# A change to a kernel

A Trainium2 kernel in Tile for eight cores. Each change is traced through the code before it is run; then its result is given, and at the end why.

## The inputs

From the reference program:

~~~python
kernel_name = 'mk_decoder_preln_d1_seqx_r8_3c0315'
~~~

The reference program's inputs, by name, type and shape, before any split over the cores:

~~~text
x: bfloat16 [8, 128, 512]
ctx_4096: bfloat16 [8, 128, 512]
L0_attn_W_in: bfloat16 [2048, 512]
L0_attn_conv_w: bfloat16 [1024, 4]
L0_attn_conv_b: bfloat16 [1024]
L0_attn_W_x: bfloat16 [64, 1024]
L0_attn_W_dt: bfloat16 [1024, 32]
L0_attn_b_dt: bfloat16 [1024]
L0_attn_A_log: bfloat16 [1024, 16]
L0_attn_D: bfloat16 [1024]
L0_attn_W_out: bfloat16 [512, 1024]
L0_xattn_Wq: bfloat16 [4096, 512]
L0_xattn_Wk: bfloat16 [1024, 512]
L0_xattn_Wv: bfloat16 [1024, 512]
L0_xattn_Wd: bfloat16 [512, 4096]
L0_ffn_A_w: bfloat16 [512, 512]
L0_ffn_B_w: bfloat16 [512, 512]
L0_ffn_Wq_w: bfloat16 [16, 512]
L0_ffn_keys: bfloat16 [64, 16]
~~~

## The kernel

This version passes the check below.

~~~python
from concourse import mybir
import concourse.bass as bass
from concourse.libnrt import PhysicalAddress, get_dma_mask_from_physical, logical_to_physical_core_id
from concourse.masks import make_identity
AF = mybir.ActivationFunctionType
ALU = mybir.AluOpType
AX = mybir.AxisListType
BF = mybir.dt.bfloat16
F32 = mybir.dt.float32
PSUM = bass.MemoryType.PSUM
NEG = -1.0e30
GM = 3
SC_ = 128.0 ** -0.5
T = 128
CORES = ("core_a", "core_b", "hbm")
def input_shard_spec():
    return {"x": (CORES, None, None), "ctx_4096": (CORES, None, None)}
def kernel(tc, ins, outs):
    nc = tc.nc
    with tc.tile_pool(name="const", bufs=1) as cp, tc.tile_pool(name="accp", bufs=1, space=PSUM) as accp:
        _body(tc, nc, ins, outs, cp, accp)
def pairs(ap, n):
    return ap.unsqueeze(2).to_broadcast([128, n, 64, 2])
def _body(tc, nc, ins, outs, cp, accp):
    V, S, G, PE = nc.vector, nc.scalar, nc.gpsimd, nc.tensor
    SY = nc.sync
    p1_pool = tc.tile_pool(name="phase1", bufs=1)
    p1 = p1_pool.__enter__()
    ET = mybir.EngineType
    sched = tc.manual_schedule(engines={ET.PE, ET.Activation, ET.DVE, ET.Pool})
    sched.__enter__()
    x_in = cp.tile([T, 512], BF, name="x_in")
    SY.dma_start(x_in[:], ins["x"][0])
    w_in = p1.tile([128, 4, 2048], BF, name="w_in")
    def load_win(j):
        SY.dma_start_transpose(w_in[:, :, j * 512:(j + 1) * 512], ins["L0_attn_W_in"][j * 512:(j + 1) * 512, :])
    cb8 = p1.tile([8, 128], BF, name="cb8")
    S.dma_start(cb8[:], ins["L0_attn_conv_b"].rearrange("(b p) -> b p", p=128))
    cw8 = p1.tile([8, 128, 4], BF, name="cw8")
    S.dma_start(cw8[:], ins["L0_attn_conv_w"].rearrange("(b p) k -> b p k", p=128))
    wdt = p1.tile([128, 8, 32], BF, name="wdt")
    S.dma_start(wdt[:], ins["L0_attn_W_dt"].rearrange("(p j) r -> p j r", j=8))
    load_win(0)
    load_win(1)
    al = p1.tile([128, 8, 16], BF, name="al")
    SY.dma_start(al[:], ins["L0_attn_A_log"].rearrange("(b p) n -> p b n", p=128))
    wx = p1.tile([128, 8, 64], BF, name="wx")
    SY.dma_start_transpose(wx[:], ins["L0_attn_W_x"][:, :])
    load_win(2)
    wdtT = p1.tile([33, 1024], BF, name="wdtT")
    SY.dma_start(wdtT[32:33, :], ins["L0_attn_b_dt"].rearrange("(o c) -> o c", o=1))
    dsk8 = p1.tile([8, 128], BF, name="dsk8")
    SY.dma_start(dsk8[:], ins["L0_attn_D"].rearrange("(b p) -> b p", p=128))
    load_win(3)
    wr_q = cp.tile([16, 512], BF, name="wr_q")
    keys = cp.tile([64, 16], BF, name="keys")
    ctxT = cp.tile([128, 4, T], BF, name="ctxT")
    SY.dma_start_transpose(ctxT[:], ins["ctx_4096"][0])
    wk = cp.tile([128, 4, 1024], BF, name="wk")
    SY.dma_start_transpose(wk[:], ins["L0_xattn_Wk"][:, :])
    wout = p1.tile([128, 8, 512], BF, name="wout")
    SY.dma_start_transpose(wout[:], ins["L0_attn_W_out"][:, :])
    SY.dma_start(wr_q[:], ins["L0_ffn_Wq_w"][:, :])
    SY.dma_start(keys[:], ins["L0_ffn_keys"][:, :])
    wv = cp.tile([128, 4, 1024], BF, name="wv")
    SY.dma_start_transpose(wv[:], ins["L0_xattn_Wv"][:, :])
    wqn = p1.tile([128, 4 * GM, 512], BF, name="wqn")
    SY.dma_start(wqn[:], ins["L0_xattn_Wq"][0:GM * 512, :].rearrange("(h p) d -> p h d", p=128))
    wq = cp.tile([128, 4, 4096 - GM * 512], BF, name="wq")
    nq = (4096 - GM * 512) // 2
    for i in range(2):
        SY.dma_start_transpose(wq[:, :, i * nq:(i + 1) * nq], ins["L0_xattn_Wq"][GM * 512 + i * nq:GM * 512 + (i + 1) * nq, :])
    wd = cp.tile([128, 32, 512], BF, name="wd")
    for i in range(2):
        SY.dma_start_transpose(wd[:, i * 16:(i + 1) * 16, :], ins["L0_xattn_Wd"][:, i * 2048:(i + 1) * 2048])
    aw = cp.tile([128, 4, 512], BF, name="aw")
    SY.dma_start_transpose(aw[:], ins["L0_ffn_A_w"][:, :])
    bw = cp.tile([128, 4, 512], BF, name="bw")
    SY.dma_start_transpose(bw[:], ins["L0_ffn_B_w"][:, :])
    ident = cp.tile([128, 128], BF, name="ident")
    make_identity(nc, ident[:])
    ident_b = ident[:].rearrange("p (l t) -> p l t", t=2).unsqueeze(1)
    mask = cp.tile([128, 128], BF, name="mask")
    G.memset(mask[:], 0.0)
    G.affine_select(out=mask[:], in_=mask[:], compare_op=ALU.is_ge, fill=NEG, base=0,
                    pattern=[[-1, 128]], channel_multiplier=1)
    oneh = p1.tile([8, 8, 128], BF, name="oneh")
    G.memset(oneh[:], 1.0)
    G.affine_select(out=oneh[:], in_=oneh[:], compare_op=ALU.is_equal, fill=0.0, base=0,
                    pattern=[[-1, 8], [0, 128]], channel_multiplier=1)
    wz = cp.tile([128, 512], BF, name="wz")
    V.memset(wz[:], 0.0)
    nhalf = cp.tile([128, 4], F32, name="nhalf")
    V.memset(nhalf[:], -0.5)
    onesr = cp.tile([1, 128], BF, name="onesr")
    V.memset(onesr[:], 1.0)
    xpad = p1.tile([128, 8, T + 3], BF, name="xpad")
    V.memset(xpad[:, :, 0:3], 0.0)
    tsT = cp.tile([33, T], BF, name="tsT")
    V.memset(tsT[32:33, :], 1.0)
    epsr = cp.tile([1, 1], BF, name="epsr")
    V.memset(epsr[:], (32 * 1e-6) ** 0.5)
    dA = []
    for i in range(6):
        t = p1.tile([128, 4, T], F32, name=f"dA{i}")
        V.memset(t[:, :, 0:1], 0.0)
        dA.append(t)
    def layernorm_T(srcs, dstT, psA, psB, tag, gain=1.0, scaled=True):
        st = cp.tile([T, 12], F32, name=f"st_{tag}")
        mv = cp.tile([T, 2], F32, name=f"mv_{tag}")
        ve = cp.tile([T, 1], F32, name=f"ve_{tag}")
        rs = cp.tile([T, 1], F32, name=f"rs_{tag}")
        nb = cp.tile([T, 1], F32, name=f"nb_{tag}")
        xa = cp.tile([T, 256], BF, name=f"xa_{tag}")
        xb = cp.tile([T, 256], BF, name=f"xb_{tag}")
        V.bn_stats(st[:, 0:6], srcs[0])
        V.bn_stats(st[:, 6:12], srcs[1])
        V.bn_aggr(mv[:], st[:])
        if scaled:
            V.tensor_scalar(ve[:], mv[:, 1:2], 1e-5, None, op0=ALU.add)
            G.tensor_tensor(rs[:], ve[:], nhalf[:, 0:1], op=ALU.pow)
            V.scalar_tensor_tensor(nb[:], mv[:, 0:1], -1.0, rs[:], op0=ALU.mult, op1=ALU.mult)
            S.activation(xb[:], srcs[1], AF.Identity, bias=nb[:], scale=rs[:])
            V.tensor_scalar(xa[:], srcs[0], mv[:, 0:1], rs[:], op0=ALU.subtract, op1=ALU.mult)
        else:
            V.tensor_scalar(nb[:], mv[:, 0:1], -1.0, None, op0=ALU.mult)
            S.activation(xb[:], srcs[1], AF.Identity, bias=nb[:])
            V.tensor_scalar(xa[:], srcs[0], mv[:, 0:1], None, op0=ALU.subtract)
            V.tensor_scalar(ve[:], mv[:, 1:2], 1e-5, None, op0=ALU.add)
            G.tensor_tensor(rs[:], ve[:], nhalf[:, 0:1], op=ALU.pow)
        for x_, ps in ((xa, psA), (xb, psB)):
            for k in range(2):
                PE.transpose(ps[:, k, :], x_[:, k * 128:(k + 1) * 128], ident[:])
        V.tensor_scalar(dstT[:, 0:2, :], psA[:], gain, None, op0=ALU.mult)
        S.mul(dstT[:, 2:4, :], psB[:], gain)
        return rs
    def warm(ps, n):
        for _ in range(n):
            PE.matmul(ps, wz[:, 0:128], wz[:], start=True, stop=True)
    u = p1.tile([128, 8, T], BF, name="u")
    sg = p1.tile([128, 8, T], BF, name="sg")
    uT = p1.tile([T, 8, 128], BF, name="uT")
    xnT = p1.tile([128, 4, T], BF, name="xnT")
    dB = p1.tile([T, 16, T], BF, name="dB")
    Cbc = p1.tile([128, 16, T], BF, name="Cbc")
    negA = cp.tile([128, 8, 16], F32, name="negA")
    diag_cw = p1.tile([128, 32, 128], BF, name="diag_cw")
    diag_D = p1.tile([128, 8, 128], BF, name="diag_D")
    KT = cp.tile([128, 8, T], BF, name="KT")
    VV = cp.tile([T, 8, 128], BF, name="VV")
    QK = cp.tile([128, GM, 4, 4, T], BF, name="QK")
    wrT = cp.tile([128, 4, 64], BF, name="wrT")
    th = p1.tile([128, 4, T], BF, name="th")
    dtu = p1.tile([128, 8, T], BF, name="dtu")
    bankA = accp.tile([T, 512], F32, name="bankA")
    bankB = accp.tile([T, 512], F32, name="bankB")
    acc = [bankA[:, 0:256], bankB[:, 0:256]]
    def acc_mm(lhsT, rhs, start=False, stop=False):
        for j in range(2):
            PE.matmul(acc[j], lhsT, rhs[:, j * 256:(j + 1) * 256], start=start, stop=stop, skip_group_check=True)
    dt_pool = tc.tile_pool(name="dtp", bufs=1, space=PSUM)
    dtp = dt_pool.__enter__()
    dtPs = [dtp.tile([128, 4, T], F32, name=f"dtP{j}") for j in range(2)]
    wp_pool = tc.tile_pool(name="wp", bufs=3, space=PSUM)
    wpp = wp_pool.__enter__()
    pp = ptp = wpp
    if True:
        warm(bankA[:], 8)
        for h in range(2):
            PE.matmul(dtPs[h][:], cb8[:], oneh[:, h * 4:(h + 1) * 4, :], start=True, stop=False, skip_group_check=True)
        trA = ptp.tile([128, 2, T], BF, name="trA", tag="w")
        trB = ptp.tile([128, 2, T], BF, name="trB", tag="w")
        layernorm_T([x_in[:, 0:256], x_in[:, 256:512]], xnT, trA, trB, "a")
        prs = []
        def proj(h):
            pr = pp.tile([128, 4, T], F32, name="pr", tag="w")
            for b in range(4):
                for k in range(4):
                    c = (h * 4 + b) * 128
                    PE.matmul(pr[:, b, :], w_in[:, k, c:c + 128], xnT[:, k, :], start=(k == 0), stop=(k == 3))
            prs.append(pr)
        cst = ptp.tile([128, 4, 8], BF, name="cst", tag="w")
        for k in range(4):
            PE.transpose(cst[:, k, :], cw8[:, :, k], ident[0:8, 0:8])
        cw2 = p1.tile([128, 8, 4, 2], BF, name="cw2")
        V.tensor_copy(cw2[:], cst[:].rearrange("p k b -> p b k").unsqueeze(3).to_broadcast([128, 8, 4, 2]))
        cw2f = cw2[:].rearrange("p b k t -> p (b k) t")
        proj(0)
        def diag_build(h):
            V.tensor_tensor(diag_cw[:, h * 16:(h + 1) * 16, :].rearrange("p n (l t) -> p n l t", t=2),
                            ident_b.to_broadcast([128, 16, 64, 2]), pairs(cw2f[:, h * 16:(h + 1) * 16, :], 16), op=ALU.mult)
        diag_build(0)
        S.copy(xpad[:, 0:4, 3:], prs[0][:])
        trw = ptp.tile([32, 8, 128], BF, name="trw", tag="w")
        for j in range(8):
            PE.transpose(trw[:, j, :], wdt[:, j, :], ident[:])
        proj(1)
        diag_build(1)
        V.tensor_copy(xpad[:, 4:8, 3:], prs[1][:])
        G.tensor_scalar(negA[:], al[:], 80.0, None, op0=ALU.min)
        S.activation(negA[:], negA[:], AF.Exp)
        S.preload_act_table(AF.Silu)
        G.tensor_scalar(negA[:], negA[:], -1.0, None, op0=ALU.mult)
        V.tensor_copy(wdtT[0:32, :].rearrange("r (p j) -> r j p", j=8), trw[:])
        for h in range(2):
            pc = dtPs[h]
            for b in range(4):
                bb = h * 4 + b
                for j in range(4):
                    PE.matmul(pc[:, b, :], diag_cw[:, bb * 4 + j, :], xpad[:, bb, j:j + T], start=False,
                              stop=(b == 3 and j == 3), skip_group_check=True)
            S.activation(u[:, h * 4:(h + 1) * 4, :], pc[:], AF.Silu)
        pgs = []
        def gate(h, lo=0, hi=4):
            if lo == 0:
                pgs.append(dtPs[0] if h else pp.tile([128, 4, T], F32, name="pg", tag="w"))
            pg = pgs[h]
            for b in range(lo, hi):
                for k in range(4):
                    c = 1024 + (h * 4 + b) * 128
                    PE.matmul(pg[:, b, :], w_in[:, k, c:c + 128], xnT[:, k, :], start=(k == 0), stop=(k == 3))
        gate(0, 0, 2)
        sp = ptp.tile([T, 33], F32, name="sp", tag="w")
        PE.matmul(sp[:, 32:33], onesr[:], epsr[:], start=True, stop=True)
        for b in range(8):
            PE.matmul(sp[:, 0:32], u[:, b, :], wx[:, b, 0:32], start=(b == 0), stop=(b == 7))
        s4 = cp.tile([T, 4], F32, name="s4")
        r4 = cp.tile([T, 4], F32, name="r4")
        sq = cp.tile([T, 40], BF, name="sq")
        S.activation(sq[:, 0:33], sp[:, 0:33], AF.Square, scale=32.0 ** -0.5, accum_out=s4[:, 0:1])
        G.tensor_tensor(r4[:, 0:1], s4[:, 0:1], nhalf[:, 0:1], op=ALU.pow)
        sbc = ptp.tile([T, 32], F32, name="sbc", tag="w")
        for b in range(8):
            PE.matmul(sbc[:], u[:, b, :], wx[:, b, 32:64], start=(b == 0), stop=(b == 7))
        S.activation(sq[:, 0:16], sbc[:, 0:16], AF.Square, scale=0.25, accum_out=s4[:, 1:2])
        S.activation(sq[:, 16:32], sbc[:, 16:32], AF.Square, scale=0.25, accum_out=s4[:, 2:3])
        gate(0, 2, 4)
        S.activation(sg[:, 0:4, :], pgs[0][:], AF.Silu)
        V.tensor_scalar(s4[:, 1:3], s4[:, 1:3], 1e-6, None, op0=ALU.add)
        G.tensor_tensor(r4[:, 1:3], s4[:, 1:3], nhalf[:, 1:3], op=ALU.pow)
        tsn = cp.tile([T, 32], BF, name="tsn")
        V.tensor_scalar(tsn[:], sp[:, 0:32], r4[:, 0:1], None, op0=ALU.mult)
        S.preload_act_table(AF.Softplus)
        warm(bankA[:], 2)
        trt = ptp.tile([32, T], BF, name="trt", tag="w")
        PE.transpose(trt[:], tsn[:], ident[:])
        warm(bankA[:], 1)
        V.tensor_copy(tsT[0:32, :], trt[:])
        for b in range(8):
            PE.matmul(dtPs[b // 4][:, b % 4, :], wdtT[:, b * 128:(b + 1) * 128], tsT[:], start=True, stop=True)
        Bn2 = cp.tile([T, 16, 2], BF, name="Bn2")
        V.tensor_scalar(Bn2[:], sbc[:, 0:16].unsqueeze(2).to_broadcast([T, 16, 2]), r4[:, 1:2], None, op0=ALU.mult)
        Cn = cp.tile([T, 16], BF, name="Cn")
        V.tensor_scalar(Cn[:], sbc[:, 16:32], r4[:, 2:3], None, op0=ALU.mult)
        for h in range(2):
            S.activation(dtPs[h][:], dtPs[h][:], AF.Softplus)
        S.preload_act_table(AF.Exp)
    def dbuild(h):
        (G if h else V).tensor_tensor(dB[:, h * 8:(h + 1) * 8, :].rearrange("p n (l t) -> p n l t", t=2),
                        ident_b.to_broadcast([128, 8, 64, 2]), pairs(Bn2[:, h * 8:(h + 1) * 8, :], 8), op=ALU.mult)
    pcbs = {}
    def cbc_mm(q):
        if q < 2:
            pcb = wpp.tile([128, 4, T], F32, name="pcb", tag="w")
        else:
            pcb = (bankA if q == 2 else bankB)[:].rearrange("p (n t) -> p n t", n=4)
        for n in range(4):
            PE.matmul(pcb[:, n, :], Cn[:, q * 4 + n:q * 4 + n + 1].to_broadcast([T, 128]), ident[:], start=True, stop=True)
        pcbs[q] = pcb[:] if q < 2 else pcb
    def cbc_evac(q):
        (V.tensor_copy if q < 2 else S.copy)(Cbc[:, q * 4:(q + 1) * 4, :], pcbs.pop(q))
    trus = {}
    def dtu_mul(h):
        V.tensor_tensor(dtu[:, h * 4:h * 4 + 4, :], dtPs[h][:], u[:, h * 4:h * 4 + 4, :], op=ALU.mult)
    def dtu_tr(h):
        tru = wpp.tile([128, 4, T], BF, name="tru", tag="w")
        for b in range(4):
            PE.transpose(tru[:, b, :], dtu[:, h * 4 + b, :], ident[:])
        trus[h] = tru
    def dtu_evac(h):
        (S.copy if h else V.tensor_copy)(uT[:, h * 4:h * 4 + 4, :], trus.pop(h)[:])
    with tc.tile_pool(name="yp", bufs=1, space=PSUM) as ypp, tc.tile_pool(name="hs", bufs=3) as hp:
        ybank = ypp.tile([128, 4, T], F32, name="ybank")
        ws, hhs, pds, ys = {}, {}, {}, {}
        def W(s):
            b, q = divmod(s, 4)
            w = wpp.tile([128, 4, T], F32, name="w", tag="w")
            for _ in range(1 if s < 2 or s in (16, 21, 23) or s >= 25 else 2):
                PE.matmul(w[:], uT[:, b, :], dB[:, q * 4:(q + 1) * 4, :], start=True, stop=True)
            ws[s] = w
        def E(s):
            b, q = divmod(s, 4)
            for n in range(4):
                S.activation(dA[s % 6][:, n, 1:], dtPs[b // 4][:, b % 4, 1:], AF.Exp, scale=negA[:, b, q * 4 + n:q * 4 + n + 1])
        def SC(s):
            if s % 2 == 0:
                hhs[s // 2] = hp.tile([128, 8, T], BF, name="hh")
                pds[s // 2] = hp.tile([128, 8, T], BF, name="pd")
            o = hhs[s // 2][:, (s % 2) * 4:(s % 2) * 4 + 4, :]
            V.tensor_tensor_scan(o.rearrange("p n l -> p (n l)"), dA[s % 6][:].rearrange("p n l -> p (n l)"),
                                 ws.pop(s)[:].rearrange("p n l -> p (n l)"), 0.0, ALU.mult, ALU.add)
        def PM(eng, h, lo, hi):
            c = (h % 2) * 8
            eng.tensor_tensor(pds[h][:, lo:hi, :], hhs[h][:, lo:hi, :], Cbc[:, c + lo:c + hi, :], op=ALU.mult)
        def Y(h):
            b = h // 2
            if h % 2 == 0:
                ys[b] = ybank[:, b % 4, :]
                PE.matmul(ys[b], diag_D[:, b, :], u[:, b, :], start=True, stop=False)
            for n in range(8):
                PE.matmul(ys[b], ident[:], pds[h][:, n, :], start=False, stop=(h % 2 == 1 and n == 7))
        def YG(b):
            yg = hp.tile([128, T], BF, name="yg")
            if b < 4:
                V.tensor_tensor(yg[:], ys.pop(b), sg[:, b, :], op=ALU.mult)
            else:
                V.scalar_tensor_tensor(yg[:], ys.pop(b), 0.5, sg[:, b, :], op0=ALU.mult, op1=ALU.mult)
            acc_mm(yg[:], wout[:, b, :], stop=(b == 7))
        kps = {}
        def kv_mm(j):
            kp = dtPs[0]
            if j < 2:
                for g in range(4):
                    for k in range(4):
                        c = (j * 4 + g) * 128
                        PE.matmul(kp[:, g, :], wk[:, k, c:c + 128], ctxT[:, k, :], start=(k == 0), stop=(k == 3))
            else:
                for k in range(4):
                    PE.matmul(kp[:], ctxT[:, k, :], wv[:, k, (j - 2) * 512:(j - 1) * 512], start=(k == 0), stop=(k == 3))
            kps[j] = kp
        def kv_evac(j):
            dst = KT if j < 2 else VV
            S.copy(dst[:, (j % 2) * 4:(j % 2) * 4 + 4, :], kps.pop(j)[:])
        mps = {}
        def qk_mm(m):
            mp = wpp.tile([128, 4, T], F32, name="mp", tag="w") if 7 <= m < 10 else dtPs[m % 2]
            for k in range(4):
                PE.matmul(mp[:, k, :], wqn[:, m, k * 128:(k + 1) * 128], KT[:, m // 4, :], start=True, stop=True)
            mps[m] = mp
        def qk_evac(m):
            S.mul(QK[:, m // 4, :, m % 4, :], mps.pop(m)[:], SC_)
        dbuild(0)
        dbuild(1)
        cbc_mm(0)
        cbc_mm(1)
        cbc_evac(0)
        dtu_mul(0)
        dtu_tr(0)
        cbc_mm(2)
        cbc_mm(3)
        cbc_evac(1)
        dtu_evac(0)
        W(0)
        dtu_mul(1)
        W(1)
        E(0)
        E(1)
        csd = wpp.tile([128, 8], BF, name="csd", tag="w")
        PE.transpose(csd[:], dsk8[:], ident[0:8, 0:8])
        dsk2 = cp.tile([128, 8, 2], BF, name="dsk2")
        E(2)
        E(3)
        mw = {27: (0,), 28: (1, 2), 29: (3, 4), 30: (5,), 31: (6,)}
        for s in range(32):
            if s + 2 < 32:
                W(s + 2)
            if s + 4 < 32:
                E(s + 4)
            SC(s)
            if s == 5:
                acc_mm(ident[:], x_in[:], start=True)
            if s == 0:
                V.tensor_copy(dsk2[:], csd[:].unsqueeze(2).to_broadcast([128, 8, 2]))
                G.tensor_tensor(diag_D[:].rearrange("p n (l t) -> p n l t", t=2), ident_b.to_broadcast([128, 8, 64, 2]),
                                pairs(dsk2[:], 8), op=ALU.mult)
                cbc_evac(2)
            if s == 1:
                cbc_evac(3)
            if s == 7:
                dtu_tr(1)
            if s == 9:
                dtu_evac(1)
            if s == 14:
                gate(1)
            if s == 16:
                S.activation(th[:], pgs[1][:], AF.Tanh, scale=0.5)
            if s == 18:
                V.scalar_tensor_tensor(sg[:, 4:8, :], th[:], 1.0, pgs[1][:], op0=ALU.add, op1=ALU.mult)
            if s in (19, 21, 23, 25):
                kv_mm((s - 19) // 2)
            if s in (20, 22, 24, 27):
                kv_evac((s - 20) // 2)
            if (s % 4 == 3 and 4 < s < 31) or s == 30:
                YG((s + 1) // 4 - 2 if s < 30 else 6)
            if s % 2 == 1:
                h = s // 2
                if h < 15:
                    PM(G, h, 0, 8)
                if h >= 1:
                    Y(h - 1)
            for m in mw.get(s, ()):
                qk_mm(m)
                qk_evac(m)
        PM(V, 15, 0, 4)
        PM(V, 15, 4, 8)
        Y(15)
        for m in (7, 8):
            qk_mm(m)
            qk_evac(m)
        YG(7)
        qk_mm(9)
        qk_evac(9)
        qk_mm(10)
        qk_mm(11)
    wp_pool.__exit__(None, None, None)
    p1_pool.__exit__(None, None, None)
    p2_pool = tc.tile_pool(name="phase2", bufs=1)
    p2 = p2_pool.__enter__()
    fin = [p2.tile([T, 256], BF, name=f"fin{j}") for j in range(2)]
    every = [p2.tile([T, 7, 256], BF, name=f"every{j}") for j in range(2)]
    x2T = p2.tile([128, 4, T], BF, name="x2T")
    with tc.tile_pool(name="s_p", bufs=2, space=PSUM) as spp, \
            tc.tile_pool(name="t_p", bufs=1, space=PSUM) as tpp, tc.tile_pool(name="o_p", bufs=1, space=PSUM) as oopp, \
            tc.tile_pool(name="as", bufs=3, reuse_waits="tile") as ap:
        wps = spp.tile([128, 4, T], F32, name="wps", tag="sp_")
        warm(wps[:].rearrange("p a b -> p (a b)"), 2)
        tr2a = tpp.tile([128, 2, T], BF, name="tr2a", tag="t")
        tr2b = oopp.tile([128, 2, T], BF, name="tr2b", tag="oP")
        rs2 = layernorm_T(acc, x2T, tr2a, tr2b, "b", scaled=False)
        nrs2 = p2.tile([T, 1], F32, name="nrs2")
        V.tensor_scalar(nrs2[:], rs2[:], -1.0, None, op0=ALU.mult)
        qk_evac(10)
        qk_evac(11)
        for j in range(2):
            G.memset(every[j][:].bitcast(F32), 0.0)
        cc_cm = tc.collective(replica_groups=[list(range(8))], shared_outs=[every[0][:], every[1][:]], sems=2)
        cc = cc_cm.__enter__()
        qps = {}
        qTs, sps, Ps, sms, Pns, pTs, oTs, nss, nms = {}, {}, {}, {}, {}, {}, {}, {}, {}
        def S1(g, lo=0, hi=4):
            qp = dtPs[(g + 1) % 2]
            for h in range(lo, hi):
                c = ((g - GM) * 4 + h) * 128
                for k in range(4):
                    PE.matmul(qp[:, h, :], wq[:, k, c:c + 128], x2T[:, k, :], start=(k == 0), stop=(k == 3))
            qps[g] = qp
        def QT(g):
            qTs[g] = ap.tile([128, 4, T], BF, name="qT", bufs=4)
            V.tensor_scalar(qTs[g][:], qps.pop(g)[:], SC_, None, op0=ALU.mult)
        def S2(g):
            sp_ = spp.tile([T, 4, T], F32, name="sp_", tag="sp_")
            if g < GM:
                for k in range(4):
                    PE.matmul(sp_[:].rearrange("p h k -> p (h k)"), x2T[:, k, :], QK[:, g, k].rearrange("p h k -> p (h k)"), start=(k == 0), stop=(k == 3))
                sps[g] = sp_
                return
            q = qTs.pop(g)
            for h in range(4):
                PE.matmul(sp_[:, h, :], q[:, h, :], KT[:, g, :], start=True, stop=True)
            sps[g] = sp_
        def SM(g):
            sp_ = sps.pop(g)
            nm = ap.tile([T, 4], F32, name="nm")
            ns = nss[g] = ap.tile([T, 4, T], F32, name="ns")
            nms[g] = nm
            for h in range(4):
                V.tensor_tensor_reduce(ns[:, h, :], sp_[:, h, :], mask[:], nrs2[:], 3.0e38, ALU.add, ALU.min, nm[:, h:h + 1])
        def SE(g, lo=0, hi=4):
            ns, nm = nss[g], nms[g]
            if lo == 0:
                Ps[g] = ap.tile([T, 4, T], BF, name="P")
                sms[g] = ap.tile([T, 4], F32, name="sm")
            for h in range(lo, hi):
                S.activation(Ps[g][:, h, :], ns[:, h, :], AF.Exp, bias=nm[:, h:h + 1], scale=-1.0, accum_out=sms[g][:, h:h + 1])
        def NR(g):
            rc = ap.tile([T, 4, 2], BF, name="rc")
            with nc.allow_low_precision("softmax weights are rounded to bf16"):
                V.reciprocal(rc[:], sms.pop(g)[:].unsqueeze(2).to_broadcast([T, 4, 2]))
            Pns[g] = ap.tile([T, 4, T], BF, name="Pn")
            (G if g in NRP else V).tensor_tensor(Pns[g][:].rearrange("p n (l t) -> p n l t", t=2), Ps.pop(g)[:].rearrange("p n (l t) -> p n l t", t=2),
                            pairs(rc[:], 4), op=ALU.mult)
        def S3(g):
            pTp = tpp.tile([128, 4, T], BF, name="pTp", tag="t")
            Pn = Pns.pop(g)
            for h in range(4):
                PE.transpose(pTp[:, h, :], Pn[:, h, :], ident[:])
            pTs[g] = ap.tile([128, 4, T], BF, name="pT")
            V.tensor_copy(pTs[g][:], pTp[:])
        def S4(g):
            oP = dtPs[g // 4] if g in (3, 5) else oopp.tile([128, 4, T], F32, name="oP", tag="oP")
            PE.matmul(oP[:], VV[:, g, :], pTs.pop(g)[:], start=True, stop=True)
            oTs[g] = ap.tile([128, 4, T], BF, name="oT", bufs=6)
            (V.tensor_copy if g in ODV else S.copy)(oTs[g][:], oP[:])
        def S5(g, lo=0, hi=4):
            oT = oTs[g]
            for j, h in [(j, h) for j in range(2) for h in range(lo, hi)] if g == 7 else [(j, h) for h in range(lo, hi) for j in range(2)]:
                PE.matmul(acc[j], oT[:, h, :], wd[:, g * 4 + h, j * 256:(j + 1) * 256], start=False,
                          stop=(g == 7 and h == 3), skip_group_check=True)
        rw = {}
        def router_w(j):
            if j == 0:
                rw["t"] = spp.tile([16, 64], BF, name="trk", tag="sp_")
                PE.transpose(rw["t"][:], keys[:], ident[0:64, 0:64])
            elif j == 1:
                rw["k"] = p2.tile([16, 64], BF, name="kT")
                S.copy(rw["k"][:], rw["t"][:])
            elif j == 2:
                rw["p"] = spp.tile([128, 4, 64], F32, name="pw", tag="sp_")
                for k in range(4):
                    PE.matmul(rw["p"][:, k, :], wr_q[:, k * 128:(k + 1) * 128], rw["k"][:], start=True, stop=True)
            else:
                S.mul(wrT[:], rw["p"][:], 0.5)
        ODV = (4,)
        NRP = (0, 1, 2)
        LSE = (3, 4)
        S2(0)
        S2(1)
        for i in range(8):
            if i >= 2:
                NR(i - 2)
            SM(i)
            if i not in LSE:
                SE(i)
            if 1 <= i < 6:
                QT(i + 2)
            if 1 <= i < 7:
                S2(i + 1)
            if i >= 5:
                S5(i - 5, 2, 4)
            if i >= 3:
                S4(i - 3)
            if i in LSE:
                SE(i)
            if i == 3:
                S1(6, 0, 2)
            if 4 <= i < 7:
                S5(i - 4, 0, 2)
            if i >= 2:
                S3(i - 2)
            if i + GM < 8:
                S1(i + GM, 2 * (i == 3))
        router_w(0)
        router_w(1)
        NR(6)
        S5(3)
        S5(4, 0, 2)
        S4(5)
        router_w(2)
        S3(6)
        NR(7)
        S5(4, 2, 4)
        S4(6)
        S5(5, 0, 2)
        S3(7)
        S5(5, 2, 4)
        S5(6, 0, 1)
        S4(7)
        S5(6, 1, 4)
        router_w(3)
        S5(7)
    dt_pool.__exit__(None, None, None)
    with tc.tile_pool(name="f_p", bufs=1, space=PSUM) as fp:
        x3T = p2.tile([128, 4, T], BF, name="x3T")
        tr3a = fp.tile([128, 2, T], BF, name="tr3a", tag="ta")
        tr3b = fp.tile([128, 2, T], BF, name="tr3b", tag="tb")
        zps = [fp.tile([T, 32, 8], F32, name=f"zp{j}") for j in range(2)]
        wps = fp.tile([T, 512], F32, name="wps", tag="wps")
        warm(wps[:], 5)
        rs3 = layernorm_T(acc, x3T, tr3a, tr3b, "c", gain=2.0, scaled=False)
        rp = fp.tile([T, 64], F32, name="rp", tag="rp")
        for k in range(4):
            PE.matmul(rp[:], x3T[:, k, :], wrT[:, k, :], start=(k == 0), stop=(k == 3))
        for j in range(2):
            for k in range(4):
                PE.matmul(zps[j][:].rearrange("p e r -> p (e r)"), x3T[:, k, :], aw[:, k, j * 256:(j + 1) * 256], start=(k == 0), stop=(k == 3))
        warm(wps[:], 3)
        m8 = p2.tile([T, 8], F32, name="m8")
        V.max(m8[:], rp[:])
        s1 = p2.tile([T, 64], F32, name="s1")
        V.match_replace(s1[:], m8[:], rp[:], -3.0e38)
        nmx = p2.tile([T, 1], F32, name="nmx")
        V.tensor_scalar(nmx[:], m8[:, 0:1], -1.0, rs3[:], op0=ALU.mult, op1=ALU.mult)
        ex = p2.tile([T, 64], F32, name="ex")
        S.activation(ex[:], rp[:], AF.Exp, bias=nmx[:], scale=rs3[:])
        zs = [p2.tile([T, 32, 8], BF, name=f"zs{j}") for j in range(2)]
        for j in range(2):
            S.activation(zs[j][:], zps[j][:], AF.Identity, scale=rs3[:])
        m8b = p2.tile([T, 8], F32, name="m8b")
        V.max(m8b[:], s1[:])
        s2 = p2.tile([T, 64], F32, name="s2")
        V.match_replace(s2[:], m8b[:], s1[:], -3.0e38)
        gt = p2.tile([T, 64, 2], BF, name="gt")
        den = p2.tile([T, 1], F32, name="den")
        V.scalar_tensor_tensor(gt[:], s2[:].unsqueeze(2).to_broadcast([T, 64, 2]), -3.0e38,
                               ex[:].unsqueeze(2).to_broadcast([T, 64, 2]), op0=ALU.is_le, op1=ALU.mult, accum_out=den[:])
        rd = p2.tile([T, 1], F32, name="rd")
        V.reciprocal(rd[:], den[:])
        diag_r = p2.tile([T, T], BF, name="diag_r")
        zg = p2.tile([T, 64, 8], BF, name="zg")
        zgf = zg[:].rearrange("p e r -> p (e r)")
        tr4s = [fp.tile([128, T], F32, name=f"tr4{j}", tag=t) for j, t in enumerate(("ta", "tb", "rp", "wps"))]
        zT = p2.tile([128, 4, T], BF, name="zT")
        for j in range(2):
            V.tensor_tensor(zg[:, j * 32:(j + 1) * 32, :].rearrange("p e (r t) -> p e r t", t=2),
                            zs[j][:].rearrange("p e (r t) -> p e r t", t=2),
                            gt[:, j * 32:(j + 1) * 32, :].unsqueeze(2).to_broadcast([T, 32, 4, 2]), op=ALU.mult)
            if j == 0:
                V.tensor_scalar(diag_r[:], ident[:], rd[:], 2.0, op0=ALU.mult, op1=ALU.mult)
            for k in range(2):
                c = (2 * j + k) * 128
                PE.matmul(tr4s[2 * j + k][:], zgf[:, c:c + 128], diag_r[:], start=True, stop=True)
        for k in range(4):
            (S.copy if k % 2 else V.tensor_copy)(zT[:, k, :], tr4s[k][:])
        for j in range(2):
            for k in range(4):
                PE.matmul(acc[j], zT[:, k, :], bw[:, k, j * 256:(j + 1) * 256], start=False, stop=(k == 3), skip_group_check=True)
            (S.copy if j == 0 else V.tensor_copy)(fin[j][:], acc[j])
    for arm in tc.SwitchCoreId([ET.Pool]):
        rank = arm.logical % 8
        root = logical_to_physical_core_id(arm.logical - rank, arm.node_id_4)
        to = PhysicalAddress.from_phys(root, node_id=arm.node_id_4)
        if rank:
            for j in range(2):
                cc.remote_dma(every[j][:, rank - 1, :], fin[j][:], remote_sem=cc.sems[j], pid=to.pnc, routing_id=to.rid,
                              dma_engine_mask=get_dma_mask_from_physical(arm.pa.phys, root))
        else:
            cc.wait_entry_barrier(synchronizes=[every[0][:], every[1][:]])
            n = sum(bin(get_dma_mask_from_physical(logical_to_physical_core_id(arm.logical + r, arm.node_id_4), root)).count("1")
                    for r in range(1, 8))
            for j in range(2):
                cc.wait_inc(cc.sems[j], n, acquire=[every[j][:]])
    cc_cm.__exit__(None, None, None)
    sched.__exit__(None, None, None)
    for j in range(2):
        SY.dma_start(out=outs[0][0, :, j * 256:(j + 1) * 256], in_=fin[j][:])
    for j in range(2):
        SY.dma_start(out=outs[0][1:8, :, j * 256:(j + 1) * 256].rearrange("r p f -> p r f"), in_=every[j][:])
    p2_pool.__exit__(None, None, None)
~~~

## The check

Each version is built for the chip and then run in the instruction-level simulator with its race detector on. The run must end, and the outputs must be finite and agree with the reference within bounds. A version can fail by a data race, a semaphore race, a deadlock, NaN or inf, wrong values, a read of memory that it has not written, or a refusal by the build. The simulator fills memory that was never written with NaN and refuses most reads of bytes that still belong to an earlier tile. Tile gives a tile its slot at its first write; tiles of one tag take their slots in the order in which the code first writes them, while other ready work may be reordered; a deadlock over slots is found when the kernel is built. The race detector takes semaphore waits and drains, with what follows from them, as order. Queue order serves between TensorE's matmuls and transposes, except in the row-tile case below; on another engine it does not order a compute instruction's write after an earlier compute instruction's read, whatever the distance. It also counts as data races, when nothing orders them, two engines on one PSUM bank and 32-partition quadrant, reads included; two matmuls from different row tiles of one tiling mode into one bank and quadrant; and two Pool instructions in which different Q7 cores both read or both write the same 16 partitions, the cores being counted from each operand's start partition. A wait on an engine's compute instruction covers its earlier compute instructions. Most reads of SBUF or PSUM bytes last written under another tensor's name are refused, padding included.

## Change 1, to the kernel above

~~~diff
--- before.py
+++ after.py
@@ -64,7 +64,7 @@
     SY.dma_start(keys[:], ins["L0_ffn_keys"][:, :])
     wv = cp.tile([128, 4, 1024], BF, name="wv")
     SY.dma_start_transpose(wv[:], ins["L0_xattn_Wv"][:, :])
-    wqn = p1.tile([128, 4 * GM, 512], BF, name="wqn")
+    wqn = cp.tile([128, 4 * GM, 512], BF, name="wqn")
     SY.dma_start(wqn[:], ins["L0_xattn_Wq"][0:GM * 512, :].rearrange("(h p) d -> p h d", p=128))
     wq = cp.tile([128, 4, 4096 - GM * 512], BF, name="wq")
     nq = (4096 - GM * 512) // 2
@@ -333,7 +333,7 @@
             S.copy(dst[:, (j % 2) * 4:(j % 2) * 4 + 4, :], kps.pop(j)[:])
         mps = {}
         def qk_mm(m):
-            mp = wpp.tile([128, 4, T], F32, name="mp", tag="w") if 7 <= m < 10 else dtPs[m % 2]
+            mp = wpp.tile([128, 4, T], F32, name="mp", tag="w") if 7 <= m < 9 else dtPs[m % 2]
             for k in range(4):
                 PE.matmul(mp[:, k, :], wqn[:, m, k * 128:(k + 1) * 128], KT[:, m // 4, :], start=True, stop=True)
             mps[m] = mp
@@ -360,7 +360,7 @@
         dsk2 = cp.tile([128, 8, 2], BF, name="dsk2")
         E(2)
         E(3)
-        mw = {27: (0,), 28: (1, 2), 29: (3, 4), 30: (5,), 31: (6,)}
+        mw = {27: (0,), 28: (1, 2), 29: (3, 4), 30: (5,)}
         for s in range(32):
             if s + 2 < 32:
                 W(s + 2)
@@ -404,14 +404,14 @@
         PM(V, 15, 0, 4)
         PM(V, 15, 4, 8)
         Y(15)
-        for m in (7, 8):
+        for m in (6, 7):
             qk_mm(m)
             qk_evac(m)
         YG(7)
+        qk_mm(8)
+        qk_evac(8)
         qk_mm(9)
-        qk_evac(9)
         qk_mm(10)
-        qk_mm(11)
     wp_pool.__exit__(None, None, None)
     p1_pool.__exit__(None, None, None)
     p2_pool = tc.tile_pool(name="phase2", bufs=1)
@@ -429,8 +429,8 @@
         rs2 = layernorm_T(acc, x2T, tr2a, tr2b, "b", scaled=False)
         nrs2 = p2.tile([T, 1], F32, name="nrs2")
         V.tensor_scalar(nrs2[:], rs2[:], -1.0, None, op0=ALU.mult)
+        qk_evac(9)
         qk_evac(10)
-        qk_evac(11)
         for j in range(2):
             G.memset(every[j][:].bitcast(F32), 0.0)
         cc_cm = tc.collective(replica_groups=[list(range(8))], shared_outs=[every[0][:], every[1][:]], sems=2)
@@ -514,6 +514,8 @@
         NRP = (0, 1, 2)
         LSE = (3, 4)
         S2(0)
+        qk_mm(11)
+        qk_evac(11)
         S2(1)
         for i in range(8):
             if i >= 2:
~~~

### Trace

1. The diff, hunk by hunk.
 - `wqn` moves from `p1` to `cp`: bf16 `[128, 12, 512]`, 12288 bytes per partition, now live to the end.
 - `qk_mm` takes a "w" slot only for m = 7 and 8; m = 9 goes to `dtPs[1]`.
 - `mw` loses `31: (6,)`.
 - After the loop the order is m = 6, 7 with evacuation, `YG(7)`, `qk_mm(8)`, `qk_evac(8)`, `qk_mm(9)`, `qk_mm(10)`.
 - Phase 2 evacuates 9 and 10 in place of 10 and 11.
 - `qk_mm(11)`, `qk_evac(11)` go between `S2(0)` and `S2(1)`: `wqn`, `KT`, `dtPs[1]`, `QK[:, 2, :, 3, :]`.

2. Is `wqn` still valid when `qk_mm(11)` reads it, after `p1_pool.__exit__`? Its writer is `SY.dma_start(wqn[:], ...)`, unchanged in shape and under the same name. The tile belongs to `cp`, which closes only when `kernel` ends, so no `p2` or `as` tile can take its bytes. The other operand, `KT[:, 2, :]`, is in `cp` and is written by `kv_evac(0)` at s=20. Both reads are covered.

3. Is there space? In phase 1 the sum of `cp` and `p1` does not change. In phase 2 `cp` has 12 KiB more, but `p1` is gone. That frees `w_in` 16384, `dA` 12288, `wout` 8192, `diag_cw` 8192, `dB` and `Cbc` 8192, and more. Against them stand `every` 7168, `fin` 1024, and `as` with `qT` 4096, `ns` 6144, `oT` 6144, and three each of `P`, `Pn`, `pT` at 9216, plus small tiles. Phase 2 stays the smaller phase; the 12 KiB do not reverse it.

4. Does every m run once and get evacuated once? s=27 gives 0, s=28 gives 1 and 2, s=29 gives 3 and 4, s=30 gives 5, and s=31 gives none. Then come 6, 7, 8 with evacuation; 9 and 10 are computed and evacuated later, and 11 follows. `mps.pop(m)` finds a key each time. `qk_mm` and `qk_evac` are Python names of `_body`, still bound after the `yp` block. For m=11 the condition `7 <= m < 9` is false, so the closed `wpp` is not asked for a tile.

5. PSUM tiles, trip by trip. m=4 uses `dtPs[0]`, m=5 `dtPs[1]`, m=6 `dtPs[0]`, m=7 and m=8 "w" slots, m=9 `dtPs[1]`, m=10 `dtPs[0]`, m=11 `dtPs[1]`. Each write to a `dtPs` tile comes after the evacuation of the previous value: 4 before 6, 5 before 9, 6 before 10, 9 before 11. Would 11 overwrite an unread 9? `qk_evac(9)` stands right after `nrs2` in program order, before `S2(0)`, so Tile records the write-after-read and puts a semaphore from ScalarE to TensorE. That also settles the bank conflict between the two engines.

6. The next users of these banks. `S1(3)` at i=0 takes `dtPs[(3+1)%2]` = `dtPs[0]`, after `qk_evac(10)`. `S1(4)` at i=1 takes `dtPs[1]`, after `qk_evac(11)`. `S4(3)` and `S4(5)` come far later. `dt_pool` closes only after `S5(7)`, so the tiles are live.

7. The "w" slots: could one fewer mp tile block anything? W(31) is written at s=29 and freed by `SC(31)`; 7 and 8 then take slots and free them by ScalarE reads. Three slots serve two such tiles, and no later "w" tile exists.

8. In-order engines under `manual_schedule`: can a cycle form? TensorE runs `S2(0)`, 11, `S2(1)`. `S2(0)` needs `x2T` and `QK[:, 0]` (m=0..3). 11 needs ScalarE's evacuation of 9, which waits on a matmul issued in phase 1. ScalarE runs the layernorm work, evac 9, evac 10, evac 11, then `SE(0)`. Evac 11 waits for TensorE's 11, which waits for nothing later on ScalarE. `SE(0)` waits for `SM(0)` on VectorE, which needs `S2(0)`, already ahead. `S2(1)` reuses the slot of `wps`, whose last use is `warm`. Every edge points backwards.

9. Values: does a reader of `QK` come too early? `S2(1)` reads `QK[:, 1]`, m=4..7, evacuated after the loop. `S2(2)` is called at i=1 and reads `QK[:, 2]`, m=8..11; evac 11 precedes it in program order, so the dependency is recorded.

10. Accumulation bits. Each matmul of 11 has `start=True, stop=True` on its own 128 columns. By the Trainium skill's PSUM page, `first_mm` clears the bits of its bank and quadrants, not the data. No open group lies in `dtPs[1]` then: 9 is finished and `S1(4)` not begun. `acc` lies in `bankA` and `bankB`, so its open sum is untouched.

11. Weighing: the riskiest access is the read of `wqn` in phase 2, closed by `wqn = cp.tile(...)`; the second is the rewrite of `dtPs[1]`, closed by the earlier `qk_evac(9)`. No fault was found on the printed lines, so the forecast is that the version passes.

Verdict before the run: it passes the check (chance of passing: 94 in 100).

### Result

The version passed the check.

## Why change 1 passed

A near version deadlocked:

~~~text
concourse.bass_interp.DeadlockException: Deadlock detected!
Core 0, ins I-1041, BassTilePoolBoundary (release boundary of pool phase1) from kernel.py::416 deadlocked waiting for instruction I-1102, InstMatmult from kernel.py::338 to complete in instruction I-1041
Core 0, ins I-1041, BassTilePoolBoundary (release boundary of pool phase1) from kernel.py::416 deadlocked waiting for instruction I-1104, InstMatmult from kernel.py::338 to complete in instruction I-1041
Core 0, ins I-1041, BassTilePoolBoundary (release boundary of pool phase1) from kernel.py::416 deadlocked waiting for instruction I-2738, BassTileRelease from test.py::544 to start in instruction I-1041
[cut]
~~~

From that version to this one:

~~~diff
--- before.py
+++ after.py
@@ -65,5 +65,5 @@
     wv = cp.tile([128, 4, 1024], BF, name="wv")
     SY.dma_start_transpose(wv[:], ins["L0_xattn_Wv"][:, :])
-    wqn = p1.tile([128, 4 * GM, 512], BF, name="wqn")
+    wqn = cp.tile([128, 4 * GM, 512], BF, name="wqn")
     SY.dma_start(wqn[:], ins["L0_xattn_Wq"][0:GM * 512, :].rearrange("(h p) d -> p h d", p=128))
     wq = cp.tile([128, 4, 4096 - GM * 512], BF, name="wq")
~~~

The place that could most easily break is the pool that owns `wqn`. `qk_mm(11)` now runs after `p1_pool.__exit__(None, None, None)`, and its matmuls read `wqn[:, m, k * 128:(k + 1) * 128]`. The line `wqn = cp.tile([128, 4 * GM, 512], BF, name="wqn")` keeps those bytes in a pool that closes only when `kernel` ends.

The near version differs in that line alone: `wqn` comes from `p1`. Its message shows `BassTilePoolBoundary (release boundary of pool phase1)` waiting for two `InstMatmult` and for a `BassTileRelease` to start. Line 338 is the `PE.matmul` of `qk_mm`, and both matmuls are numbered after the boundary (I-1102 and I-1104 against I-1041); `qk_mm(11)` is the only call of `qk_mm` after that exit. The release is likely that of `wqn`; the message does not name its tile. The boundary must wait for every reader of a phase-1 tile. The late matmuls stand in TensorE order behind `S2(0)`, which needs `x2T`, a `phase2` tile opened after that boundary. So the boundary waits for matmuls that wait for work behind the boundary. The rule that a pool's release waits for its tiles' readers comes from the message; the cycle through `x2T` is read from the code.

With `wqn` in `cp`, the phase-1 boundary has no reader of `wqn` to wait for.

On a chip. No chip run of this version is shown, and a pass in the simulator leaves that open.

The trace in hindsight. The forecast was right. Step 2 decided it: `wqn` lives in `cp`, so no phase-2 tile takes its bytes. It named the reuse of bytes as the danger; the near version shows that the first failure would be a deadlock at the release of `phase1`. Step 8 asked about a cycle and closed it through engine order without mentioning that boundary, so the reason was incomplete rather than false. Step 5's order of 9 before 11 on `dtPs[1]` agrees with the pass, and the doubt on space in step 3 is settled by the build. Step 9 has one false detail: of m=4..7 only 6 and 7 are evacuated after the loop, while 4 and 5 are evacuated inside it, at s=29 and s=30. All four still precede `S2(1)`, so its conclusion holds.

To carry over. When a read of a tile is moved past the exit of its pool, check which pool owns the tile, and whether the moved reader stands behind work that needs a pool opened after that exit.
